# Partition placement of the two batch halves, and the building of the convolution tap matrix and averaging masks on GpSimd

A Trainium2 kernel in raw Bass, reviewed for correctness before it was run.

## The reference

~~~python
import numpy as np
import jax
import jax.numpy as jnp
def _softmax(x, axis=-1):
    return jax.nn.softmax(x, axis=axis)
def _gelu(x):
    return jax.nn.gelu(x, approximate=True)
def _silu(x):
    return jax.nn.silu(x)
def _sigmoid(x):
    return jax.nn.sigmoid(x)
def _layernorm(x, axis=-1, eps=1e-5):
    m = jnp.mean(x, axis=axis, keepdims=True)
    v = jnp.var(x, axis=axis, keepdims=True)
    return (x - m) / jnp.sqrt(v + eps)
def _scatter_add(tgt, idx, src, axis=0):
    return tgt.at[idx].add(src)
def _segment_sum(src, seg, n):
    return jax.ops.segment_sum(src, seg, n)
kernel_name = 'mk_conv_preact_d1_conv_nchw384_624409'
def setup_inputs(seed: int = 0):
    np.random.seed(seed)
    _w = jnp.asarray
    def _rec_inputs():
        import jax
        import jax.numpy as jnp
        _gk = jax.random.key(seed)
        x = -0.0001476 + 0.9999 * jax.random.normal(jax.random.fold_in(_gk, 1), (32, 384, 56, 56), jnp.float32)
        return x
    x = _rec_inputs()
    def _L0_conv_setup():
        import jax, jax.numpy as jnp
        import numpy as np
        B, C, H, W = (32, 384, 56, 56)
        key = jax.random.key(seed)
        k1, k2, k3 = jax.random.split(key, 3)
        x = jax.random.normal(k1, (B, C, H, W), dtype=jnp.float32)
        weight = jax.random.normal(k2, (C, 1, H, 1), dtype=jnp.float32) * 0.02
        bias = jax.random.normal(k3, (C,), dtype=jnp.float32)
        return {'x': x, 'weight': weight, 'bias': bias}
    _L0_conv_all = _L0_conv_setup()
    _L0_conv_in = {k: v for k, v in _L0_conv_all.items() if k in ('weight', 'bias', )}
    del _L0_conv_all
    return {
        "x": x,
        "L0_conv_weight": _L0_conv_in["weight"],
        "L0_conv_bias": _L0_conv_in["bias"],
    }
def reference(x, L0_conv_weight, L0_conv_bias):
    import jax
    import jax.numpy as jnp
    def _L0_conv_ref(x, weight, bias):
        import jax, jax.numpy as jnp
        import numpy as np
        B, C, H, W = (32, 384, 56, 56)
        x_cat = jnp.concatenate([x, x[:, :, :-1, :]], axis=2)
        out = jax.lax.conv_general_dilated(x_cat, weight, window_strides=(1, 1), padding='VALID', dimension_numbers=('NCHW', 'OIHW', 'NCHW'), feature_group_count=x.shape[1])
        return out + bias[None, :, None, None]
    def _gn(v, G=32, eps=1e-5):
        B_, C_, H_, W_ = v.shape
        g = v.reshape(B_, G, C_ // G, H_, W_)
        m = jnp.mean(g, axis=(2, 3, 4), keepdims=True)
        s = jnp.var(g, axis=(2, 3, 4), keepdims=True)
        return ((g - m) / jnp.sqrt(s + eps)).reshape(v.shape)
    def _ln_c(v, eps=1e-6):
        m = jnp.mean(v, axis=1, keepdims=True)
        s = jnp.var(v, axis=1, keepdims=True)
        return (v - m) / jnp.sqrt(s + eps)
    def _ln_t(v, eps=1e-5):
        m = jnp.mean(v, axis=-1, keepdims=True)
        s = jnp.var(v, axis=-1, keepdims=True)
        return (v - m) / jnp.sqrt(s + eps)
    def _to_tokens(v):
        B_, C_, H_, W_ = v.shape
        return v.reshape(B_, C_, H_ * W_).transpose(0, 2, 1)
    def _from_tokens(t, like):
        B_, C_, H_, W_ = like.shape
        return t.transpose(0, 2, 1).reshape(B_, C_, H_, W_)
    x = x + _L0_conv_ref(_gn(x), L0_conv_weight, L0_conv_bias)
    return x
_drawn_inputs = setup_inputs
def setup_inputs(seed=0):
    import zlib
    import numpy as np
    out = dict(_drawn_inputs(seed))
    spreads = {}
    factors = {}
    for name, (base, spread) in spreads.items():
        noise = np.random.default_rng([zlib.crc32(name.encode()), seed]).standard_normal(out[name].shape)
        drawn = base * np.exp(spread * noise) if base else spread * noise
        out[name] = jnp.asarray(drawn.astype(out[name].dtype))
    for name, factor in factors.items():
        out[name] = (out[name] * factor).astype(out[name].dtype)
    return out
~~~

## The kernel before

This version passed the check below.

~~~python
import itertools
from contextlib import ExitStack
import concourse.bass as bass
from concourse import mybir
ALU = mybir.AluOpType
ACT = mybir.ActivationFunctionType
AXIS = mybir.AxisListType
F32 = mybir.dt.float32
B, C, H, W = 32, 384, 56, 56
GROUPS = 32
CG = C // GROUPS
EPS = 1e-5
PAR = 2
P = 128
SIDE = P // PAR
QUARTER = SIDE // 2
LANES = ((4, 5, 6, 3), (0, 1, 2, 3))
SHARED = 3
SPARE_ROWS = ((3, QUARTER), (P - QUARTER + 3, P))
DATA = PAR * H
PIECES = ((0, P, 2, 0), (1, P, 4, 64), (35, 99, 4, 96))
WIDE = (3, P, 4)
WIDE_ROWS = 32
WIDE_SLOTS = (0, 1)
BP = 8
HALVES = 2
CH = CG // HALVES
ROW = CH * W
FREE = BP * ROW
N = BP * W
UNITS = GROUPS * B // (PAR * BP)
PER_GROUP = UNITS // GROUPS
COUNT = CG * H * W
SUBS = HALVES * BP * 2
BLOCK = SIDE * CG
TAPS = PAR * BLOCK
XS = 6
NS = 2
RS = 4
BANKS = 6
KEEP = 4
LEAD_STATS = 3
LEAD_COEF = 2
LEAD_NORM = 1
DVE_CH = (0, 2, 4, 6, 8, 10)
ACT_CH = (1, 3, 5, 7, 9, 11)
def row_of(i):
    q, g, j = i // QUARTER, i % QUARTER // 4, i % 4
    return 8 * LANES[q][j] + g
def is_data(p):
    return not (p % 4 == 3 and any(a <= p < b for a, b in SPARE_ROWS))
def through(channels, u, c):
    return u * len(channels) + sum(k <= c for k in channels)
def build(nc, x, wide, taps, bias, out):
    with ExitStack() as ctx:
        def sb(name, shape):
            return ctx.enter_context(nc.sbuf_tensor(name, shape, F32))
        def psum(name, shape):
            return ctx.enter_context(nc.psum_tensor(name, shape, F32))
        def sem(name):
            return ctx.enter_context(nc.semaphore(name))
        xt = sb("xt", [P, XS, HALVES, FREE])
        xn = sb("xn", [P, NS, HALVES, FREE])
        kept = sb("kept", [P, KEEP, N])
        runs = sb("runs", [P, 2, TAPS])
        bias_all = sb("bias_all", [P, C])
        neg_mean = sb("neg_mean", [P, P])
        avg = sb("avg", [P, P])
        avg_dev = sb("avg_dev", [P, P])
        eps = sb("eps", [P, 1])
        warm = sb("warm", [P, 1])
        three_halves = sb("three_halves", [P, BP])
        st = sb("st", [P, RS, HALVES, BP, 6])
        mpart = sb("mpart", [P, BP, 2])
        msum = sb("msum", [P, RS, BP])
        nmean = sb("nmean", [P, RS, BP])
        dev = sb("dev", [P, RS, SUBS])
        var = sb("var", [P, RS, BP])
        std = sb("std", [P, RS, BP])
        r0 = sb("r0", [P, RS, BP])
        hv = sb("hv", [P, BP])
        newt = sb("newt", [P, BP])
        rstd = sb("rstd", [P, RS, BP])
        shift = sb("shift", [P, RS, BP])
        conv = [psum(f"conv{p}", [P, 512]) for p in range(BANKS)]
        p_mean = psum("p_mean", [P, 512])
        p_var = psum("p_var", [P, 512])
        slot_zeroed = [sem(f"slot_zeroed{s}") for s in range(XS)]
        x_loaded = [[sem(f"x_loaded{s}_{h}") for h in range(HALVES)] for s in range(XS)]
        out_stored = [[sem(f"out_stored{s}_{h}") for h in range(HALVES)] for s in range(XS)]
        taps_loaded = [sem(f"taps_loaded{s}") for s in range(2)]
        bias_loaded = sem("bias_loaded")
        consts_set = sem("consts_set")
        runs_zeroed = sem("runs_zeroed")
        taps_laid = sem("taps_laid")
        pool_link = sem("pool_link")
        stats_ready = sem("stats_ready")
        msum_ready = sem("msum_ready")
        mean_ready = sem("mean_ready")
        nmean_ready = sem("nmean_ready")
        dev_ready = sem("dev_ready")
        pvar_ready = sem("pvar_ready")
        var_ready = sem("var_ready")
        std_ready = sem("std_ready")
        r0_ready = sem("r0_ready")
        coef_ready = sem("coef_ready")
        norm_ready = sem("norm_ready")
        conv_ready = sem("conv_ready")
        dve_taken = sem("dve_taken")
        act_evicted = sem("act_evicted")
        pool_added = sem("pool_added")
        def channel_of(tile, slot, c):
            half = tile[0:P, slot, c // CH, :].rearrange("k (b c w) -> k b c w", b=BP, c=CH)
            return half[:, :, c % CH, :]
        def bias_of(u, c):
            k = u // PER_GROUP * CG + c
            return bias_all[:, k:k + 1]
        def kept_of(u, c):
            return kept[:, (through(ACT_CH, u, c) - 1) % KEEP, :].rearrange("k (b w) -> k b w", b=BP)
        def bank(c):
            return conv[c % BANKS][:, 0:N]
        def bank_bw(c):
            return bank(c).rearrange("k (b w) -> k b w", b=BP)
        block = ctx.enter_context(nc.Block())
        @block.sync
        def _(sp):
            def load(n, h):
                if n >= UNITS:
                    return
                slot = n % XS
                if n >= XS:
                    sp.wait_ge(out_stored[slot][h], 16 * len(PIECES) * (n // XS))
                for a, b, step, row in PIECES[:2]:
                    sp.dma_start(xt[a:b:step, slot, h, :], x[n, row:row + len(range(a, b, step)), h, :]
                                 ).then_inc(x_loaded[slot][h], 16)
                if n in WIDE_SLOTS:
                    a, b, step = WIDE
                    sp.dma_start(xt[a:b:step, slot, h, :], wide[n, :, h, :]).then_inc(x_loaded[slot][h], 16)
                else:
                    a, b, step, row = PIECES[2]
                    sp.dma_start(xt[a:b:step, slot, h, :], x[n, row:DATA, h, :]).then_inc(x_loaded[slot][h], 16)
            def load_taps(g):
                sp.dma_start(runs[0:SIDE, g % 2, 0:BLOCK], taps[g]).then_inc(taps_loaded[g % 2], 16)
            def store(u, h):
                last = (h + 1) * CH - 1
                sp.wait_ge(dve_taken, through(DVE_CH, u, last))
                sp.wait_ge(pool_added, through(ACT_CH, u, last))
                for a, b, step, row in PIECES:
                    sp.dma_start(out[u, row:row + len(range(a, b, step)), h, :], xt[a:b:step, u % XS, h, :]
                                 ).then_inc(out_stored[u % XS][h], 16)
            for h in range(HALVES):
                load(0, h)
            for h in range(HALVES):
                load(1, h)
            sp.wait_ge(runs_zeroed, 1)
            load_taps(0)
            sp.dma_start(bias_all[:], bias).then_inc(bias_loaded, 16)
            for n in range(2, XS):
                sp.wait_ge(slot_zeroed[n], 1)
                for h in range(HALVES):
                    load(n, h)
                if n == 3:
                    load_taps(1)
            for u in range(UNITS):
                for h in range(HALVES):
                    store(u, h)
                    g = u // PER_GROUP + 2
                    if h == 1 and u % PER_GROUP == PER_GROUP - 1 and g < GROUPS:
                        load_taps(g)
                    if u >= 1:
                        load(u - 1 + XS, h)
            for s in range(XS):
                for h in range(HALVES):
                    sp.wait_ge(out_stored[s][h], 16 * len(PIECES) * len(range(s, UNITS, XS)))
        @block.gpsimd
        def _(pool):
            link = itertools.count(1)
            def chained(ins):
                ins.then_inc(pool_link, 1)
                pool.wait_ge(pool_link, next(link))
            part = 1.0 / (H * SUBS // BP)
            for m, value in ((neg_mean, -part), (avg, 1.0 / COUNT), (avg_dev, part)):
                chained(nc.gpsimd.memset(m[:], 0.0))
                for par in range(PAR):
                    side = slice(par * SIDE, (par + 1) * SIDE)
                    chained(nc.gpsimd.memset(m[side, side], value))
                for a, b in SPARE_ROWS:
                    chained(nc.gpsimd.memset(m[:, a:b:4], 0.0))
            nc.gpsimd.memset(three_halves[:], 1.5).then_inc(consts_set, 1)
            pool.wait_ge(consts_set, 2)
            nc.gpsimd.memset(xt[:, 4, :, :], 0.0).then_inc(slot_zeroed[4], 1)
            def add_means(n):
                r = n % RS
                pool.wait_ge(stats_ready, n + 1)
                chained(nc.gpsimd.tensor_tensor(
                    mpart[:], st[:, r, 0, :, :].rearrange("k b (e f) -> k b e f", e=2)[:, :, :, 1],
                    st[:, r, 1, :, :].rearrange("k b (e f) -> k b e f", e=2)[:, :, :, 1], ALU.add))
                nc.gpsimd.tensor_tensor(msum[:, r, :], mpart[:, :, 0], mpart[:, :, 1], ALU.add
                                        ).then_inc(msum_ready, 1)
            def deviations(n):
                r = n % RS
                pool.wait_ge(nmean_ready, n + 1)
                d = dev[:, r, :].rearrange("k (h b e) -> k h b e", h=HALVES, b=BP)
                for h in range(HALVES):
                    means = st[:, r, h, :, :].rearrange("k b (e f) -> k b e f", e=2)[:, :, :, 1]
                    nm = nmean[:, r, :].rearrange("k (b o) -> k b o", o=1).broadcast_to([P, BP, 2])
                    ins = nc.gpsimd.tensor_tensor(d[:, h], means, nm, ALU.add)
                    ins.then_inc(pool_link, 1)
                    top = next(link)
                pool.wait_ge(pool_link, top)
                nc.gpsimd.tensor_tensor(dev[:, r, :], dev[:, r, :], dev[:, r, :], ALU.mult).then_inc(dev_ready, 1)
            def newton(n):
                r = n % RS
                pool.wait_ge(var_ready, n + 1)
                chained(nc.gpsimd.tensor_scalar(hv[:], var[:, r, :], EPS, -0.5, ALU.add, ALU.mult))
                pool.wait_ge(r0_ready, n + 1)
                chained(nc.gpsimd.tensor_tensor(newt[:], r0[:, r, :], r0[:, r, :], ALU.mult))
                chained(nc.gpsimd.tensor_tensor(newt[:], newt[:], hv[:], ALU.mult))
                chained(nc.gpsimd.tensor_tensor(newt[:], newt[:], three_halves[:], ALU.add))
                chained(nc.gpsimd.tensor_tensor(rstd[:, r, :], newt[:], r0[:, r, :], ALU.mult))
                nc.gpsimd.tensor_tensor(shift[:, r, :], nmean[:, r, :], rstd[:, r, :], ALU.mult
                                        ).then_inc(coef_ready, 1)
            def add_x(u, c):
                pool.wait_ge(act_evicted, through(ACT_CH, u, c))
                cell = channel_of(xt, u % XS, c)
                nc.gpsimd.tensor_tensor(cell, cell, kept_of(u, c), ALU.add).then_inc(pool_added, 1)
            for n in range(LEAD_COEF):
                add_means(n)
                deviations(n)
                newton(n)
            add_means(LEAD_COEF)
            nc.gpsimd.memset(xt[:, 5, :, :], 0.0).then_inc(slot_zeroed[5], 1)
            for u in range(UNITS):
                n = u + LEAD_COEF
                add_x(u, ACT_CH[0])
                if n < UNITS:
                    deviations(n)
                for c in ACT_CH[1:4]:
                    add_x(u, c)
                if n < UNITS:
                    newton(n)
                add_x(u, ACT_CH[4])
                if n + 1 < UNITS:
                    add_means(n + 1)
                add_x(u, ACT_CH[5])
        @block.vector
        def _(dve):
            nc.vector.memset(eps[:], EPS).then_inc(consts_set, 1)
            nc.vector.memset(runs[:], 0.0).then_inc(runs_zeroed, 1)
            def stats(n, k0, k1):
                for k in range(k0, k1):
                    h, b = k // BP, k % BP
                    if b == 0:
                        dve.wait_ge(x_loaded[n % XS][h], 16 * len(PIECES) * (n // XS + 1))
                    ins = nc.vector.bn_stats(st[:, n % RS, h, b, :], xt[0:P, n % XS, h, b * ROW:(b + 1) * ROW])
                if k1 == HALVES * BP:
                    ins.then_inc(stats_ready, 1)
            def lay_out(g):
                dve.wait_ge(taps_loaded[g % 2], 16 * (g // 2 + 1))
                src = runs[0:SIDE, g % 2, 0:BLOCK].rearrange("k (t j c) -> k t j c", j=4, c=CG)
                dst = runs[SIDE:P, g % 2, BLOCK:TAPS].rearrange("k (t j c) -> k t j c", j=4, c=CG)
                nc.vector.tensor_copy(dst[:, :, 0:SHARED, :], src[:, :, 0:SHARED, :])
                nc.vector.tensor_copy(dst[:, 0:8, SHARED, :], src[:, 8:16, SHARED, :]).then_inc(taps_laid, 1)
            def add_vars(n):
                dve.wait_ge(pvar_ready, n + 1)
                parts = p_var[:, n % RS * SUBS:(n % RS + 1) * SUBS]
                nc.vector.tensor_reduce(var[:, n % RS, :], parts.rearrange("k (h b e) -> k b h e", h=HALVES, b=BP),
                                        AXIS.XY, ALU.add).then_inc(var_ready, 1)
            def invert(n):
                dve.wait_ge(std_ready, n + 1)
                nc.vector.reciprocal(r0[:, n % RS, :], std[:, n % RS, :]).then_inc(r0_ready, 1)
            def take(u, c):
                dve.wait_ge(conv_ready, u * CG + c + 1)
                cell = channel_of(xt, u % XS, c)
                nc.vector.scalar_tensor_tensor(out=cell, in0=bank_bw(c), scalar=bias_of(u, c), in1=cell,
                                               op0=ALU.add, op1=ALU.add).then_inc(dve_taken, 1)
            ALL = HALVES * BP
            stats(0, 0, ALL)
            stats(1, 0, ALL // 2)
            add_vars(0)
            stats(1, ALL // 2, ALL * 3 // 4)
            invert(0)
            stats(1, ALL * 3 // 4, ALL)
            lay_out(0)
            stats(2, 0, ALL // 2)
            add_vars(1)
            stats(2, ALL // 2, ALL * 3 // 4)
            invert(1)
            stats(2, ALL * 3 // 4, ALL)
            dve.wait_ge(bias_loaded, 16)
            ends = (3, 6, 8, 11, 13, 16)
            for u in range(UNITS):
                for k, c in enumerate(DVE_CH):
                    if u + LEAD_STATS < UNITS:
                        stats(u + LEAD_STATS, ends[k - 1] if k else 0, ends[k])
                    take(u, c)
                    if k == 1 and u % PER_GROUP == PER_GROUP - 1 and u + 1 < UNITS:
                        lay_out((u + 1) // PER_GROUP)
                    if u + LEAD_COEF < UNITS:
                        if k == 3:
                            add_vars(u + LEAD_COEF)
                        if k == 4:
                            invert(u + LEAD_COEF)
        @block.scalar
        def _(act):
            def negmean(n):
                act.wait_ge(mean_ready, n + 1)
                nc.scalar.copy(nmean[:, n % RS, :], p_mean[:, n % RS * BP:(n % RS + 1) * BP]
                               ).then_inc(nmean_ready, 1)
            def root(n):
                act.wait_ge(var_ready, n + 1)
                nc.scalar.activation(std[:, n % RS, :], var[:, n % RS, :], ACT.Sqrt, bias=eps[:, 0:1]
                                     ).then_inc(std_ready, 1)
            def normalize(n, b0, b1):
                if b0 == 0:
                    act.wait_ge(coef_ready, n + 1)
                    if n >= NS:
                        act.wait_ge(conv_ready, (n - NS + 1) * CG)
                for b in range(b0, b1):
                    part = slice(b * ROW, (b + 1) * ROW)
                    ins = nc.scalar.activation(xn[:, n % NS, :, part], xt[0:P, n % XS, :, part], ACT.Identity,
                                               scale=rstd[:, n % RS, b:b + 1], bias=shift[:, n % RS, b:b + 1])
                if b1 == BP:
                    ins.then_inc(norm_ready, 1)
            def evict(u, c):
                act.wait_ge(conv_ready, u * CG + c + 1)
                if through(ACT_CH, u, c) > KEEP:
                    act.wait_ge(pool_added, through(ACT_CH, u, c) - KEEP)
                nc.scalar.activation(kept_of(u, c), bank_bw(c), ACT.Identity, bias=bias_of(u, c)
                                     ).then_inc(act_evicted, 1)
            for n in (2, 3):
                nc.scalar.memzero(xt[:, n, :, :]).then_inc(slot_zeroed[n], 1)
            act.wait_ge(consts_set, 2)
            nc.scalar.activation(warm[:], eps[:], ACT.Sqrt)
            negmean(0)
            root(0)
            negmean(1)
            normalize(0, 0, 2)
            root(1)
            normalize(0, 2, BP)
            act.wait_ge(bias_loaded, 16)
            for u in range(UNITS):
                n, m = u + LEAD_NORM, u + LEAD_COEF
                if n < UNITS:
                    normalize(n, 0, 2)
                evict(u, ACT_CH[0])
                if m < UNITS:
                    negmean(m)
                if n < UNITS:
                    normalize(n, 2, 4)
                evict(u, ACT_CH[1])
                if n < UNITS:
                    normalize(n, 4, 5)
                evict(u, ACT_CH[2])
                if n < UNITS:
                    normalize(n, 5, 7)
                evict(u, ACT_CH[3])
                if m < UNITS:
                    root(m)
                if n < UNITS:
                    normalize(n, 7, BP)
                for c in ACT_CH[4:]:
                    evict(u, c)
        @block.tensor
        def _(pe):
            def mean(n):
                pe.wait_ge(msum_ready, n + 1)
                nc.tensor.matmul(p_mean[:, n % RS * BP:(n % RS + 1) * BP], neg_mean[:], msum[:, n % RS, :],
                                 start=True, stop=True).then_inc(mean_ready, 1)
            def variance(n):
                r = n % RS
                dst = p_var[:, r * SUBS:(r + 1) * SUBS]
                squares = st[:, r].rearrange("k h b (e f) -> k (h b e) f", e=2)[:, :, 2]
                pe.wait_ge(dev_ready, n + 1)
                nc.tensor.matmul(dst, avg[:], squares, start=True, stop=False)
                nc.tensor.matmul(dst, avg_dev[:], dev[:, r, :], start=False, stop=True).then_inc(pvar_ready, 1)
            def convolve(u, c):
                if c == 0:
                    pe.wait_ge(norm_ready, u + 1)
                    if u % PER_GROUP == 0:
                        pe.wait_ge(taps_laid, u // PER_GROUP + 1)
                before = u * CG + c - BANKS
                if before >= 0:
                    v, k = before // CG, before % CG
                    if k in DVE_CH:
                        pe.wait_ge(dve_taken, through(DVE_CH, v, k))
                    else:
                        pe.wait_ge(act_evicted, through(ACT_CH, v, k))
                lay = runs[:, u // PER_GROUP % 2, :].rearrange("k (m c) -> k m c", c=CG)
                nc.tensor.matmul(bank(c), lay[:, :, c], channel_of(xn, u % NS, c), start=True, stop=True
                                 ).then_inc(conv_ready, 1)
            pe.wait_ge(consts_set, 2)
            for n in range(LEAD_COEF):
                mean(n)
                variance(n)
            for u in range(UNITS):
                n = u + LEAD_COEF
                for c in range(CG):
                    convolve(u, c)
                    if n < UNITS:
                        if c == 2:
                            mean(n)
                        if c == 5:
                            variance(n)
def kernel(x, L0_conv_weight, L0_conv_bias):
    import numpy as np
    import concourse.bacc as bacc
    from concourse.bass_utils import run_bass_kernel_spmd
    x = np.asarray(x)
    rows = np.array([row_of(p % SIDE) for a, b, step, _ in PIECES for p in range(a, b, step)])
    sides = np.array([p // SIDE for a, b, step, _ in PIECES for p in range(a, b, step)])
    xs = x.reshape(PER_GROUP, BP, PAR, GROUPS, HALVES, CH, H, W).transpose(3, 0, 2, 6, 4, 1, 5, 7)
    xs = np.ascontiguousarray(xs).reshape(UNITS, PAR, H, HALVES, FREE)
    placed = xs[:, sides, rows]
    held = [is_data(p) for p in range(*WIDE)]
    wide = np.zeros((len(WIDE_SLOTS), WIDE_ROWS, HALVES, FREE), np.float32)
    wide[:, held] = placed[list(WIDE_SLOTS), PIECES[2][3]:]
    w = np.asarray(L0_conv_weight).reshape(GROUPS, CG, H)
    side_rows = np.array([row_of(i) for i in range(SIDE)])
    lag = (side_rows[:, None] - side_rows[None, :]) % H
    ws = np.take(w, lag, axis=2).transpose(0, 2, 3, 1)
    ws = np.where(np.array([is_data(i) for i in range(SIDE)])[:, None], ws, np.float32(0))
    ws = np.ascontiguousarray(ws).reshape(GROUPS, SIDE, BLOCK)
    bs = np.zeros((P, C), np.float32)
    bs[[is_data(p) for p in range(P)]] = np.asarray(L0_conv_bias)
    nc = bacc.Bacc("TRN2", target_bir_lowering=False, num_devices=1)
    arrays = {"x": placed, "wide": wide, "taps": ws, "bias": bs}
    aps = [nc.dram_tensor(k, a.shape, F32, kind="ExternalInput").ap() for k, a in arrays.items()]
    out = nc.dram_tensor("out", (UNITS, DATA, HALVES, FREE), F32, kind="ExternalOutput").ap()
    build(nc, *aps, out)
    got = run_bass_kernel_spmd(nc, [arrays], core_ids=[0]).results[0]["out"]
    y = np.empty((UNITS, PAR, H, HALVES, FREE), np.float32)
    y[:, sides, rows] = got
    got = y.reshape(GROUPS, PER_GROUP, PAR, H, HALVES, BP, CH, W).transpose(1, 5, 2, 0, 4, 6, 3, 7)
    return np.ascontiguousarray(got).reshape(B, C, H, W)
~~~

## The change

The two image halves no longer own partitions 0–63 and 64–127. One fills the two inner quadrants, and the other takes the outer quadrants plus every fourth partition of quadrant 1. DMA now brings in the inner tap block and the few rows that reach outwards. GpSimd derives the outer quadrants' taps with four whole-quadrant copies per group, which takes that copying off VectorE. The averaging matrices are built from a parity flag per partition instead of from rectangular memsets.

~~~diff
--- before.py
+++ after.py
@@ -11,13 +11,14 @@
 CG = C // GROUPS
 EPS = 1e-5
 PAR = 2
 P = 128
-SIDE = P // PAR
-QUARTER = SIDE // 2
-LANES = ((4, 5, 6, 3), (0, 1, 2, 3))
-SHARED = 3
-SPARE_ROWS = ((3, QUARTER), (P - QUARTER + 3, P))
+QUARTER = 32
+GAP = None
+LANES = (((GAP, GAP, GAP, GAP), (0, 1, 2, GAP), (3, 4, 5, 6), (GAP, GAP, GAP, GAP)),
+         ((0, 1, 2, GAP), (GAP, GAP, GAP, 6), (GAP, GAP, GAP, GAP), (3, 4, 5, GAP)))
+INNER = slice(QUARTER, 3 * QUARTER)
+LAST_ODD = (35, 64, 4)
 DATA = PAR * H
 PIECES = ((0, P, 2, 0), (1, P, 4, 64), (35, 99, 4, 96))
 WIDE = (3, P, 4)
 WIDE_ROWS = 32
@@ -31,10 +32,13 @@
 UNITS = GROUPS * B // (PAR * BP)
 PER_GROUP = UNITS // GROUPS
 COUNT = CG * H * W
 SUBS = HALVES * BP * 2
-BLOCK = SIDE * CG
-TAPS = PAR * BLOCK
+TAPS = P * CG
+INNER_ROWS = 2 * QUARTER
+INNER_TAPS = INNER_ROWS * CG
+ODD_ROWS = 8
+COPIES = 4
 XS = 6
 NS = 2
 RS = 4
 BANKS = 6
@@ -43,16 +47,17 @@
 LEAD_COEF = 2
 LEAD_NORM = 1
 DVE_CH = (0, 2, 4, 6, 8, 10)
 ACT_CH = (1, 3, 5, 7, 9, 11)
-def row_of(i):
-    q, g, j = i // QUARTER, i % QUARTER // 4, i % 4
-    return 8 * LANES[q][j] + g
-def is_data(p):
-    return not (p % 4 == 3 and any(a <= p < b for a, b in SPARE_ROWS))
+def place(p):
+    q, g, j = p // QUARTER, p % QUARTER // 4, p % 4
+    for par in range(PAR):
+        if LANES[par][q][j] is not GAP:
+            return par, 8 * LANES[par][q][j] + g
+    return None
 def through(channels, u, c):
     return u * len(channels) + sum(k <= c for k in channels)
-def build(nc, x, wide, taps, bias, out):
+def build(nc, x, wide, inner_taps, outer_taps, bias, out):
     with ExitStack() as ctx:
         def sb(name, shape):
             return ctx.enter_context(nc.sbuf_tensor(name, shape, F32))
         def psum(name, shape):
@@ -66,8 +71,12 @@
         bias_all = sb("bias_all", [P, C])
         neg_mean = sb("neg_mean", [P, P])
         avg = sb("avg", [P, P])
         avg_dev = sb("avg_dev", [P, P])
+        spots = sb("spots", [P, ODD_ROWS])
+        is_odd = sb("is_odd", [P, 1])
+        is_even = sb("is_even", [P, 1])
+        same = sb("same", [P, P])
         eps = sb("eps", [P, 1])
         warm = sb("warm", [P, 1])
         three_halves = sb("three_halves", [P, BP])
         st = sb("st", [P, RS, HALVES, BP, 6])
@@ -87,9 +96,10 @@
         p_var = psum("p_var", [P, 512])
         slot_zeroed = [sem(f"slot_zeroed{s}") for s in range(XS)]
         x_loaded = [[sem(f"x_loaded{s}_{h}") for h in range(HALVES)] for s in range(XS)]
         out_stored = [[sem(f"out_stored{s}_{h}") for h in range(HALVES)] for s in range(XS)]
-        taps_loaded = [sem(f"taps_loaded{s}") for s in range(2)]
+        inner_loaded = [sem(f"inner_loaded{s}") for s in range(2)]
+        outer_loaded = [sem(f"outer_loaded{s}") for s in range(2)]
         bias_loaded = sem("bias_loaded")
         consts_set = sem("consts_set")
         runs_zeroed = sem("runs_zeroed")
         taps_laid = sem("taps_laid")
@@ -139,9 +149,13 @@
                 else:
                     a, b, step, row = PIECES[2]
                     sp.dma_start(xt[a:b:step, slot, h, :], x[n, row:DATA, h, :]).then_inc(x_loaded[slot][h], 16)
             def load_taps(g):
-                sp.dma_start(runs[0:SIDE, g % 2, 0:BLOCK], taps[g]).then_inc(taps_loaded[g % 2], 16)
+                a, b, step = LAST_ODD
+                sp.dma_start(runs[INNER, g % 2, QUARTER * CG:QUARTER * CG + INNER_TAPS], inner_taps[g]
+                             ).then_inc(inner_loaded[g % 2], 16)
+                outer = runs[a:b:step, g % 2, :].rearrange("k (r t) -> k r t", r=4)[:, 0:4:3, :]
+                sp.dma_start(outer, outer_taps[g]).then_inc(outer_loaded[g % 2], 16)
             def store(u, h):
                 last = (h + 1) * CH - 1
                 sp.wait_ge(dve_taken, through(DVE_CH, u, last))
                 sp.wait_ge(pool_added, through(ACT_CH, u, last))
@@ -177,16 +191,31 @@
             link = itertools.count(1)
             def chained(ins):
                 ins.then_inc(pool_link, 1)
                 pool.wait_ge(pool_link, next(link))
+            first, _, step = LAST_ODD
+            chained(nc.gpsimd.memset(spots[:], 0.0))
+            chained(nc.gpsimd.affine_select(out=spots[:], in_=spots[:], compare_op=ALU.not_equal, fill=1.0,
+                                            base=-first, pattern=[[-step, ODD_ROWS]], channel_multiplier=1))
+            for n in (4, 2, 1):
+                chained(nc.gpsimd.tensor_tensor(spots[:, 0:n], spots[:, 0:n], spots[:, n:2 * n], ALU.add))
+            chained(nc.gpsimd.memset(is_odd[:], 0.0))
+            for q in (0, 3):
+                chained(nc.gpsimd.memset(is_odd[q * QUARTER:(q + 1) * QUARTER, :], 1.0))
+            chained(nc.gpsimd.tensor_tensor(is_odd[:], is_odd[:], spots[:, 0:1], ALU.add))
+            chained(nc.gpsimd.tensor_scalar(is_even[:], is_odd[:], -1.0, 1.0, ALU.mult, ALU.add))
+            chained(nc.gpsimd.memset(same[:], 0.0))
+            for par, flag in ((0, is_even), (1, is_odd)):
+                for q in range(4):
+                    held = [j for j in range(4) if LANES[par][q][j] is not GAP]
+                    if held:
+                        lo, width = held[0], len(held)
+                        cols = same[:, q * QUARTER:(q + 1) * QUARTER].rearrange("k (g j) -> k g j", j=4)
+                        wide_flag = flag[:].rearrange("k (g j) -> k g j", j=1).broadcast_to([P, 8, width])
+                        chained(nc.gpsimd.tensor_copy(cols[:, :, lo:lo + width], wide_flag))
             part = 1.0 / (H * SUBS // BP)
             for m, value in ((neg_mean, -part), (avg, 1.0 / COUNT), (avg_dev, part)):
-                chained(nc.gpsimd.memset(m[:], 0.0))
-                for par in range(PAR):
-                    side = slice(par * SIDE, (par + 1) * SIDE)
-                    chained(nc.gpsimd.memset(m[side, side], value))
-                for a, b in SPARE_ROWS:
-                    chained(nc.gpsimd.memset(m[:, a:b:4], 0.0))
+                chained(nc.gpsimd.tensor_scalar(m[:], same[:], value, None, ALU.mult))
             nc.gpsimd.memset(three_halves[:], 1.5).then_inc(consts_set, 1)
             pool.wait_ge(consts_set, 2)
             nc.gpsimd.memset(xt[:, 4, :, :], 0.0).then_inc(slot_zeroed[4], 1)
             def add_means(n):
@@ -219,8 +248,18 @@
                 chained(nc.gpsimd.tensor_tensor(newt[:], newt[:], three_halves[:], ALU.add))
                 chained(nc.gpsimd.tensor_tensor(rstd[:, r, :], newt[:], r0[:, r, :], ALU.mult))
                 nc.gpsimd.tensor_tensor(shift[:, r, :], nmean[:, r, :], rstd[:, r, :], ALU.mult
                                         ).then_inc(coef_ready, 1)
+            def lay_out(g, q):
+                src = runs[q * QUARTER:(q + 1) * QUARTER, g % 2, :].rearrange("k (r t c) -> k r t c", r=4, c=4 * CG)
+                at = (0, 3)[q - 1] * QUARTER
+                dst = runs[at:at + QUARTER, g % 2, :].rearrange("k (r t c) -> k r t c", r=4, c=4 * CG)
+                done = COPIES * g + COPIES // 2 * (q - 1)
+                pool.wait_ge(inner_loaded[g % 2], 16 * (g // 2 + 1))
+                nc.gpsimd.tensor_copy(dst[:, 0:4:3, :, 0:3 * CG], src[:, 1:3, :, 0:3 * CG]).then_inc(taps_laid, 1)
+                pool.wait_ge(taps_laid, done + 1)
+                nc.gpsimd.tensor_copy(dst[:, 1, :, 3 * CG:4 * CG], src[:, 2, :, 3 * CG:4 * CG]).then_inc(taps_laid, 1)
+                pool.wait_ge(taps_laid, done + 2)
             def add_x(u, c):
                 pool.wait_ge(act_evicted, through(ACT_CH, u, c))
                 cell = channel_of(xt, u % XS, c)
                 nc.gpsimd.tensor_tensor(cell, cell, kept_of(u, c), ALU.add).then_inc(pool_added, 1)
@@ -228,16 +267,27 @@
                 add_means(n)
                 deviations(n)
                 newton(n)
             add_means(LEAD_COEF)
+            pool.wait_ge(msum_ready, LEAD_COEF + 1)
+            lay_out(0, 1)
+            lay_out(0, 2)
             nc.gpsimd.memset(xt[:, 5, :, :], 0.0).then_inc(slot_zeroed[5], 1)
             for u in range(UNITS):
                 n = u + LEAD_COEF
                 add_x(u, ACT_CH[0])
                 if n < UNITS:
                     deviations(n)
-                for c in ACT_CH[1:4]:
-                    add_x(u, c)
+                next_group = u % PER_GROUP == PER_GROUP - 1 and u + 1 < UNITS
+                add_x(u, ACT_CH[1])
+                if next_group:
+                    pool.wait_ge(pool_added, through(ACT_CH, u, ACT_CH[1]))
+                    lay_out((u + 1) // PER_GROUP, 1)
+                add_x(u, ACT_CH[2])
+                if next_group:
+                    pool.wait_ge(pool_added, through(ACT_CH, u, ACT_CH[2]))
+                    lay_out((u + 1) // PER_GROUP, 2)
+                add_x(u, ACT_CH[3])
                 if n < UNITS:
                     newton(n)
                 add_x(u, ACT_CH[4])
                 if n + 1 < UNITS:
@@ -254,14 +304,8 @@
                         dve.wait_ge(x_loaded[n % XS][h], 16 * len(PIECES) * (n // XS + 1))
                     ins = nc.vector.bn_stats(st[:, n % RS, h, b, :], xt[0:P, n % XS, h, b * ROW:(b + 1) * ROW])
                 if k1 == HALVES * BP:
                     ins.then_inc(stats_ready, 1)
-            def lay_out(g):
-                dve.wait_ge(taps_loaded[g % 2], 16 * (g // 2 + 1))
-                src = runs[0:SIDE, g % 2, 0:BLOCK].rearrange("k (t j c) -> k t j c", j=4, c=CG)
-                dst = runs[SIDE:P, g % 2, BLOCK:TAPS].rearrange("k (t j c) -> k t j c", j=4, c=CG)
-                nc.vector.tensor_copy(dst[:, :, 0:SHARED, :], src[:, :, 0:SHARED, :])
-                nc.vector.tensor_copy(dst[:, 0:8, SHARED, :], src[:, 8:16, SHARED, :]).then_inc(taps_laid, 1)
             def add_vars(n):
                 dve.wait_ge(pvar_ready, n + 1)
                 parts = p_var[:, n % RS * SUBS:(n % RS + 1) * SUBS]
                 nc.vector.tensor_reduce(var[:, n % RS, :], parts.rearrange("k (h b e) -> k b h e", h=HALVES, b=BP),
@@ -280,9 +324,8 @@
             add_vars(0)
             stats(1, ALL // 2, ALL * 3 // 4)
             invert(0)
             stats(1, ALL * 3 // 4, ALL)
-            lay_out(0)
             stats(2, 0, ALL // 2)
             add_vars(1)
             stats(2, ALL // 2, ALL * 3 // 4)
             invert(1)
@@ -293,10 +336,8 @@
                 for k, c in enumerate(DVE_CH):
                     if u + LEAD_STATS < UNITS:
                         stats(u + LEAD_STATS, ends[k - 1] if k else 0, ends[k])
                     take(u, c)
-                    if k == 1 and u % PER_GROUP == PER_GROUP - 1 and u + 1 < UNITS:
-                        lay_out((u + 1) // PER_GROUP)
                     if u + LEAD_COEF < UNITS:
                         if k == 3:
                             add_vars(u + LEAD_COEF)
                         if k == 4:
@@ -377,9 +418,11 @@
             def convolve(u, c):
                 if c == 0:
                     pe.wait_ge(norm_ready, u + 1)
                     if u % PER_GROUP == 0:
-                        pe.wait_ge(taps_laid, u // PER_GROUP + 1)
+                        g = u // PER_GROUP
+                        pe.wait_ge(taps_laid, COPIES * (g + 1))
+                        pe.wait_ge(outer_loaded[g % 2], 16 * (g // 2 + 1))
                 before = u * CG + c - BANKS
                 if before >= 0:
                     v, k = before // CG, before % CG
                     if k in DVE_CH:
@@ -406,26 +449,32 @@
     import numpy as np
     import concourse.bacc as bacc
     from concourse.bass_utils import run_bass_kernel_spmd
     x = np.asarray(x)
-    rows = np.array([row_of(p % SIDE) for a, b, step, _ in PIECES for p in range(a, b, step)])
-    sides = np.array([p // SIDE for a, b, step, _ in PIECES for p in range(a, b, step)])
+    places = [place(p) for p in range(P)]
+    held = [p for a, b, step, _ in PIECES for p in range(a, b, step)]
+    sides = np.array([places[p][0] for p in held])
+    rows = np.array([places[p][1] for p in held])
     xs = x.reshape(PER_GROUP, BP, PAR, GROUPS, HALVES, CH, H, W).transpose(3, 0, 2, 6, 4, 1, 5, 7)
     xs = np.ascontiguousarray(xs).reshape(UNITS, PAR, H, HALVES, FREE)
     placed = xs[:, sides, rows]
-    held = [is_data(p) for p in range(*WIDE)]
+    full = [places[p] is not None for p in range(*WIDE)]
     wide = np.zeros((len(WIDE_SLOTS), WIDE_ROWS, HALVES, FREE), np.float32)
-    wide[:, held] = placed[list(WIDE_SLOTS), PIECES[2][3]:]
+    wide[:, full] = placed[list(WIDE_SLOTS), PIECES[2][3]:]
     w = np.asarray(L0_conv_weight).reshape(GROUPS, CG, H)
-    side_rows = np.array([row_of(i) for i in range(SIDE)])
-    lag = (side_rows[:, None] - side_rows[None, :]) % H
-    ws = np.take(w, lag, axis=2).transpose(0, 2, 3, 1)
-    ws = np.where(np.array([is_data(i) for i in range(SIDE)])[:, None], ws, np.float32(0))
-    ws = np.ascontiguousarray(ws).reshape(GROUPS, SIDE, BLOCK)
+    ws = np.zeros((GROUPS, P, P, CG), np.float32)
+    for par in range(PAR):
+        at = np.array([p for p in range(P) if places[p] and places[p][0] == par])
+        row = np.array([places[p][1] for p in at])
+        lag = (row[:, None] - row[None, :]) % H
+        ws[:, at[:, None], at[None, :]] = np.take(w, lag, axis=2).transpose(0, 2, 3, 1)
+    inner = np.ascontiguousarray(ws[:, INNER, INNER]).reshape(GROUPS, INNER_ROWS, INNER_TAPS)
+    outer = ws[:, slice(*LAST_ODD)].reshape(GROUPS, ODD_ROWS, 4, QUARTER * CG)[:, :, [0, 3]]
+    outer = np.ascontiguousarray(outer)
     bs = np.zeros((P, C), np.float32)
-    bs[[is_data(p) for p in range(P)]] = np.asarray(L0_conv_bias)
+    bs[held] = np.asarray(L0_conv_bias)
     nc = bacc.Bacc("TRN2", target_bir_lowering=False, num_devices=1)
-    arrays = {"x": placed, "wide": wide, "taps": ws, "bias": bs}
+    arrays = {"x": placed, "wide": wide, "inner_taps": inner, "outer_taps": outer, "bias": bs}
     aps = [nc.dram_tensor(k, a.shape, F32, kind="ExternalInput").ap() for k, a in arrays.items()]
     out = nc.dram_tensor("out", (UNITS, DATA, HALVES, FREE), F32, kind="ExternalOutput").ap()
     build(nc, *aps, out)
     got = run_bass_kernel_spmd(nc, [arrays], core_ids=[0]).results[0]["out"]
~~~

## The check

The check is the build for the chip, then a run in the instruction-level simulator with its race detector on. The run must end, and the outputs must be finite and agree with the reference within bounds. The ways it can end:

A. it passes
B. a data race: two accesses to the same memory (SBUF, PSUM or DRAM) that nothing orders, a PSUM bank conflict among them
C. a semaphore race: a wait that different increments can meet, or an increment or clear that is not ordered with a wait and can change what the wait sees
D. deadlock or hang: instructions wait on each other for ever, whether the build finds the cycle, the simulator stops, or the run times out
E. NaN or inf turns up in an output or on the way
F. wrong values: finite, but they differ from the reference by more than the check allows
G. a read of memory that was never written or still holds another tile's data, or an access out of bounds
H. the build refuses the kernel: no space, an operand or instruction that the hardware rules do not allow, or a check of the builder such as low-precision accumulation
I. the chip stops the program with an error

## The review, before the run

**Placement.** `LANES` gives par 0 lanes 0–2 in q1 and 3–6 in q2. Par 1 gets lanes 0–2 in q0, lane 6 at q1 j=3, and lanes 3–5 in q3. That is 56 rows each. The gaps are partitions 3..31 and 99..127 in steps of 4, as before, so `PIECES` and `WIDE` still fit. `places[p]` is never None for a partition in `held`.

**Tap matrix.**
- The inner DMA fills rows 32–95, columns 384–1151, which covers all of par 0 and lane 6 of par 1 to itself.
- The outer DMA fills rows 35,39..63 (8 rows) at r=0 and r=3, which is lane 6 of par 1 to the outer outputs. The shapes are [8, 2, 384] on both sides.
- `lay_out` copies r=1,2 to r=0,3 for j=0..2 (`0:3 * CG`), then r=2 j=3 to r=1 j=3. Lanes 0–2, 3–5 and 6 land on the matching par 1 outputs.
- Rows copied from 35,39.. hold zeros there, because par 1 inputs do not reach par 0 outputs.
- Rows 99,103.. receive lane 6 taps that are not zero, so this is a doubtful place. It needs `xn` to be zero on those partitions.
- Output columns at j=3 of r=0 and r=3 stay zero, since the copies stop at `3 * CG` and `outer` carries zeros. `bias` and the `same` columns are zero there too. So `nmean` and `shift` are 0, `xt` stays 0 and the product is 0.

**Masks.** `affine_select` with base −35 and pattern `[[-4, 8]]` puts ones at p=35+4i. The 4, 2, 1 additions gather them into column 0. `is_odd` is then q0, q3 and lane 6, and `is_even` is its complement. Spare rows count as odd but hold zero statistics. Every step is `chained`, and `consts_set` is raised after the chain.

**Ordering on `runs`.**
- DVE's memset precedes the Pool copies through `runs_zeroed`, SP, the DMA, then `pool.wait_ge(inner_loaded[g % 2], ...)`. The `xt` spare rows already rely on the same kind of chain.
- The inner and outer DMAs have separate semaphores and disjoint bytes. Pool reads only r=1,2, so an outer load still in flight does no harm.
- PE waits for `COPIES * (g + 1)` and for `outer_loaded`. Inner data reaches PE through Pool's own wait.
- `done` is 4g for q=1 and 4g+2 for q=2. The copies raise the count to 4g+1 through 4g+4, each one waited on, and PE needs 4g+4.
- Reuse by `lay_out(g+1)`: it follows `add_x(u, 3)` in the last unit of group g. That implies `conv_ready` past convolve(u, 3), so PE has finished group g−1 in that slot.
- Reuse by `load_taps(g+2)`: it follows `store(u, 1)` of group g's last unit. That waits for `pool_added` through channel 11, hence for PE's last matmul of group g and Pool's earlier copies.

**Deadlock.** At the start, `load_taps(0)` needs only `runs_zeroed`. `lay_out(0, ...)` comes after `add_means(2)`, whose `stats_ready` no longer involves taps. `slot_zeroed[5]` comes later, but nothing before it needs slot 5. In the loop, `deviations(n)` runs before the copies, so `variance` is never held by them. Load g+1 was issued two units earlier.

**Pool cores.** The Trainium skill's GPSIMD Engine Reference says consecutive Pool instructions do not order the Q7 cores. Each cross-quadrant copy is preceded by a wait on the previous Pool completion (`msum_ready` 3, or `pool_added` 6u+2 and 6u+3) and followed by a wait on its own. The copies read DMA data only.

**Space and rules.** The new tensors add about 550 bytes to about 198 KB per partition. Compute operands start at 0, 32, 64 or 96 with 32 rows, or span all 128. The copies have at most three free dimensions. No use of `SIDE`, `BLOCK` or `SPARE_ROWS` remains.

**Least trust:** the Pool `tensor_copy` between quadrants in `lay_out`, as regards what the builder and the race detector accept.

A 86%, B 4%, C 2%, D 2%, E 0.5%, F 2%, G 0.5%, H 2.5%, I 0.5%.

Forecast: A

## The result

The version passed the check.

## An earlier try

An earlier version of this change failed with a data race:

~~~text
RaceCondition: Single-core race (core 0)
WRITE(runs) without proper synchronization with prior op WRITE(runs) that updates taps_loaded0 to 16, but this WRITE only waited on taps_loaded0 >= 0. Both are SDMA packets (numbered per (queue, engine) ring, over the whole run, in the order their producers registered them): prior is packets on HWDGE queue of SP (qSPDynamicHW) engines 0,1,2,3,4,5,6,7,8,9,10,11,12,13,14,15 (#12 on engine 0); current is packets on HWDGE queue of SP (qSPDynamicHW) engines 0,1,2,3,4,5,6,7 (#13 on engine 0): same ring (engine 0), but no packet from #12 up to (not including) #13 carries DMB or WB, and a bit on the l [cut]
Prior Instruction I-65 :  SP DMACopy wait:S[runs_zeroed]>=1 out=[dt.float32@runs_set+98688:[[3072, 64], [1, 768]]] in=[dt.float32@even_taps_set:[[768, 64], [1, 768]]] queue=qSPDynamicHW mode=Copy oob_is_err=True cce_op=AluOpType.bypass single_packet=False ant_dge_precooked=False  update:S[taps_loaded0]+=16
[cut]
~~~

From that version to this one:

~~~diff
--- before.py
+++ after.py
@@ -16,7 +16,7 @@
 GAP = None
 LANES = (((GAP, GAP, GAP, GAP), (0, 1, 2, GAP), (3, 4, 5, 6), (GAP, GAP, GAP, GAP)),
          ((0, 1, 2, GAP), (GAP, GAP, GAP, 6), (GAP, GAP, GAP, GAP), (3, 4, 5, GAP)))
-EVEN = slice(QUARTER, 3 * QUARTER)
+INNER = slice(QUARTER, 3 * QUARTER)
 LAST_ODD = (35, 64, 4)
 DATA = PAR * H
 PIECES = ((0, P, 2, 0), (1, P, 4, 64), (35, 99, 4, 96))
@@ -34,8 +34,8 @@
 COUNT = CG * H * W
 SUBS = HALVES * BP * 2
 TAPS = P * CG
-EVEN_ROWS = 2 * QUARTER
-EVEN_TAPS = EVEN_ROWS * CG
+INNER_ROWS = 2 * QUARTER
+INNER_TAPS = INNER_ROWS * CG
 ODD_ROWS = 8
 COPIES = 4
 XS = 6
@@ -56,7 +56,7 @@
     return None
 def through(channels, u, c):
     return u * len(channels) + sum(k <= c for k in channels)
-def build(nc, x, wide, even_taps, odd_taps, bias, out):
+def build(nc, x, wide, inner_taps, outer_taps, bias, out):
     with ExitStack() as ctx:
         def sb(name, shape):
             return ctx.enter_context(nc.sbuf_tensor(name, shape, F32))
@@ -97,8 +97,8 @@
         slot_zeroed = [sem(f"slot_zeroed{s}") for s in range(XS)]
         x_loaded = [[sem(f"x_loaded{s}_{h}") for h in range(HALVES)] for s in range(XS)]
         out_stored = [[sem(f"out_stored{s}_{h}") for h in range(HALVES)] for s in range(XS)]
-        taps_loaded = [sem(f"taps_loaded{s}") for s in range(2)]
-        odd_loaded = [sem(f"odd_loaded{s}") for s in range(2)]
+        inner_loaded = [sem(f"inner_loaded{s}") for s in range(2)]
+        outer_loaded = [sem(f"outer_loaded{s}") for s in range(2)]
         bias_loaded = sem("bias_loaded")
         consts_set = sem("consts_set")
         runs_zeroed = sem("runs_zeroed")
@@ -151,9 +151,10 @@
                     sp.dma_start(xt[a:b:step, slot, h, :], x[n, row:DATA, h, :]).then_inc(x_loaded[slot][h], 16)
             def load_taps(g):
                 a, b, step = LAST_ODD
-                sp.dma_start(runs[EVEN, g % 2, QUARTER * CG:QUARTER * CG + EVEN_TAPS], even_taps[g]
-                             ).then_inc(taps_loaded[g % 2], 16)
-                sp.dma_start(runs[a:b:step, g % 2, :], odd_taps[g]).then_inc(odd_loaded[g % 2], 16)
+                sp.dma_start(runs[INNER, g % 2, QUARTER * CG:QUARTER * CG + INNER_TAPS], inner_taps[g]
+                             ).then_inc(inner_loaded[g % 2], 16)
+                outer = runs[a:b:step, g % 2, :].rearrange("k (r t) -> k r t", r=4)[:, 0:4:3, :]
+                sp.dma_start(outer, outer_taps[g]).then_inc(outer_loaded[g % 2], 16)
             def store(u, h):
                 last = (h + 1) * CH - 1
                 sp.wait_ge(dve_taken, through(DVE_CH, u, last))
@@ -249,13 +250,15 @@
                 nc.gpsimd.tensor_tensor(shift[:, r, :], nmean[:, r, :], rstd[:, r, :], ALU.mult
                                         ).then_inc(coef_ready, 1)
             def lay_out(g, q):
-                if q == 1:
-                    pool.wait_ge(taps_loaded[g % 2], 16 * (g // 2 + 1))
                 src = runs[q * QUARTER:(q + 1) * QUARTER, g % 2, :].rearrange("k (r t c) -> k r t c", r=4, c=4 * CG)
                 at = (0, 3)[q - 1] * QUARTER
                 dst = runs[at:at + QUARTER, g % 2, :].rearrange("k (r t c) -> k r t c", r=4, c=4 * CG)
+                done = COPIES * g + COPIES // 2 * (q - 1)
+                pool.wait_ge(inner_loaded[g % 2], 16 * (g // 2 + 1))
                 nc.gpsimd.tensor_copy(dst[:, 0:4:3, :, 0:3 * CG], src[:, 1:3, :, 0:3 * CG]).then_inc(taps_laid, 1)
+                pool.wait_ge(taps_laid, done + 1)
                 nc.gpsimd.tensor_copy(dst[:, 1, :, 3 * CG:4 * CG], src[:, 2, :, 3 * CG:4 * CG]).then_inc(taps_laid, 1)
+                pool.wait_ge(taps_laid, done + 2)
             def add_x(u, c):
                 pool.wait_ge(act_evicted, through(ACT_CH, u, c))
                 cell = channel_of(xt, u % XS, c)
@@ -265,6 +268,7 @@
                 deviations(n)
                 newton(n)
             add_means(LEAD_COEF)
+            pool.wait_ge(msum_ready, LEAD_COEF + 1)
             lay_out(0, 1)
             lay_out(0, 2)
             nc.gpsimd.memset(xt[:, 5, :, :], 0.0).then_inc(slot_zeroed[5], 1)
@@ -276,9 +280,11 @@
                 next_group = u % PER_GROUP == PER_GROUP - 1 and u + 1 < UNITS
                 add_x(u, ACT_CH[1])
                 if next_group:
+                    pool.wait_ge(pool_added, through(ACT_CH, u, ACT_CH[1]))
                     lay_out((u + 1) // PER_GROUP, 1)
                 add_x(u, ACT_CH[2])
                 if next_group:
+                    pool.wait_ge(pool_added, through(ACT_CH, u, ACT_CH[2]))
                     lay_out((u + 1) // PER_GROUP, 2)
                 add_x(u, ACT_CH[3])
                 if n < UNITS:
@@ -415,7 +421,7 @@
                     if u % PER_GROUP == 0:
                         g = u // PER_GROUP
                         pe.wait_ge(taps_laid, COPIES * (g + 1))
-                        pe.wait_ge(odd_loaded[g % 2], 16 * (g // 2 + 1))
+                        pe.wait_ge(outer_loaded[g % 2], 16 * (g // 2 + 1))
                 before = u * CG + c - BANKS
                 if before >= 0:
                     v, k = before // CG, before % CG
@@ -461,13 +467,13 @@
         row = np.array([places[p][1] for p in at])
         lag = (row[:, None] - row[None, :]) % H
         ws[:, at[:, None], at[None, :]] = np.take(w, lag, axis=2).transpose(0, 2, 3, 1)
-    evens = np.where(np.array([pl is not None and pl[0] == 0 for pl in places])[None, :, None, None], ws, 0)
-    evens = np.ascontiguousarray(evens[:, EVEN, EVEN]).reshape(GROUPS, EVEN_ROWS, EVEN_TAPS)
-    odds = np.ascontiguousarray(ws[:, slice(*LAST_ODD)]).reshape(GROUPS, ODD_ROWS, TAPS)
+    inner = np.ascontiguousarray(ws[:, INNER, INNER]).reshape(GROUPS, INNER_ROWS, INNER_TAPS)
+    outer = ws[:, slice(*LAST_ODD)].reshape(GROUPS, ODD_ROWS, 4, QUARTER * CG)[:, :, [0, 3]]
+    outer = np.ascontiguousarray(outer)
     bs = np.zeros((P, C), np.float32)
     bs[held] = np.asarray(L0_conv_bias)
     nc = bacc.Bacc("TRN2", target_bir_lowering=False, num_devices=1)
-    arrays = {"x": placed, "wide": wide, "even_taps": evens, "odd_taps": odds, "bias": bs}
+    arrays = {"x": placed, "wide": wide, "inner_taps": inner, "outer_taps": outer, "bias": bs}
     aps = [nc.dram_tensor(k, a.shape, F32, kind="ExternalInput").ap() for k, a in arrays.items()]
     out = nc.dram_tensor("out", (UNITS, DATA, HALVES, FREE), F32, kind="ExternalOutput").ap()
     build(nc, *aps, out)
~~~

## Which parts matter

Each of these was run through the same check:

- the change without its part at lines 232 to 239 (from `nc.gpsimd.memset(xt[:, 5, :, :], 0.0).then_inc(slot_zeroed[5], 1)`) of the kernel before: deadlocked ("DeadlockException: Deadlock detected! / simulate(): machine quiescent with 37 timeline(s) still parked — deadlock: /   core 0 I-1369: parked on SemWait { wait: SyncWait { sync_type: semaphore, id: 152, ant_name: Some("act_evicted"), wait_mode: sem_ge_imm, wait_value: Some(1), wait_reg: None }, receive_overhead_ns: 35 }")

## Why

**Inner against outer load.** `load_taps` issues two DMAs from SP with no wait between them. `inner_taps` fills partitions 32–95, columns 384–1151 of a slot. The second goes to partitions 35, 39, …, 63. The view `.rearrange("k (r t) -> k r t", r=4)[:, 0:4:3, :]` confines it to r=0 and r=3, which are columns 0–383 and 1152–1535. No byte is named twice, so no order is needed.

The earlier try shows the slip. There the second DMA wrote `runs[a:b:step, g % 2, :]`, the whole row, so eight partitions overlapped the first in columns 384–1151. The race detector reported a write on `runs` that had only waited for `taps_loaded0 >= 0`. The prior write in the report starts at element 98688, which is 32 × 3072 + 384, and has 64 rows of 768.

Being on one SP queue did not help. The Trainium skill's "DMA: Bandwidth & Descriptors" says two DMAs on one engine and queue are not ordered in their writes. In that try `evens` also held zeros in the par 1 rows. Had the first write landed last, it would have wiped the taps from lane 6 to itself (consequence not run). Now `inner` is cut from the unmasked `ws`, so those taps arrive once.

**Outer load against the Pool copies.** `lay_out` waits only for `inner_loaded`, yet partitions 35…63 are in its q=1 source. It reads r=1 and r=2 (`src[:, 1:3, ...]`, `src[:, 2, ...]`), and the outer DMA writes r=0 and r=3. With the earlier whole-row write these reads could also have met a load in flight. The report, which is cut, does not show that pair.

**Copies against TensorE.** Four copies per group raise `taps_laid`, and `convolve` waits for `COPIES * (g + 1)` and for `outer_loaded`. Only Pool raises `taps_laid`, and the `done + 1` and `done + 2` waits run through 4g+1 … 4g+4.

The run without the part at lines 232 to 239 removes both the start-up and the in-loop `lay_out` calls, and VectorE's copies are already gone. `taps_laid` then stays at 0. In code order:
- TensorE stops in `convolve(0, 0)`, before any convolution raises `conv_ready`.
- ScalarE's `evict(0, 1)` needs `conv_ready` 2.
- Pool's `add_x(0, 1)` needs `act_evicted` 1, which is the parked wait printed.

The TensorE and ScalarE links are read from the code. This is starvation rather than a cycle, and it shows that the calls are what feeds TensorE.

**Slot reuse.** `PER_GROUP` is 2. `lay_out(g+1)` runs in unit 2g+1 after `add_x(u, 3)`, whose wait on `act_evicted` implies that TensorE has finished group g−1, the slot's last reader. `load_taps(g+2)` follows `store(u, 1)` of group g's last unit, which waits for `dve_taken` and `pool_added` through its last channels.

**Spare partitions.** Rows 99, 103, … receive nonzero lane 6 taps, because the q=2 copy takes whole quadrants. They multiply zeros. `same` has zero columns there, so `nmean` and `shift` are 0. `xt` starts at zero and receives zero convolution and zero bias. Widening the first copy to all four j would also fill the spare output columns of r=3 in rows that hold data, and put nonzero data into `xt` at partitions 99, 103, … (not run).

**Not settled.** The fix also added the waits on `msum_ready`, `pool_added` and `taps_laid`, and repeated the `inner_loaded` wait for q=2. No run removes any of these alone. The copies read only DMA-written bytes and write disjoint ones, so the code shows no data hazard between Pool instructions that they close.

## On a chip

The simulator pass does not show how a GpSimd `tensor_copy` whose output starts in a different quadrant from its input behaves on a chip. The Trainium skill's "GPSIMD Engine Reference" says each core works on its native 16 partitions for `tensor_tensor` and `iota`, and nothing shown measures this cross-quadrant copy.

## The review in hindsight

The forecast was right. The deciding step was "The inner and outer DMAs have separate semaphores and disjoint bytes. Pool reads only r=1,2, so an outer load still in flight does no harm." That is exactly the place where the earlier try raced, and the numbers behind it stand under the tap matrix: columns 384–1151 against r=0 and r=3.

The semaphore count of 4g+1 to 4g+4 against `COPIES * (g + 1)` agrees with the run that lost the `lay_out` calls and starved. The zero argument for rows 99, 103, … was also worked through instead of being taken on trust.

The ranking is open to question. The least trust went to the Pool copies between quadrants. The two DMAs into the same partitions, issued back to back, got one line, although only the column split keeps them apart.

## What to carry to other kernels

When one load is split into two DMAs, write out the partition and column ranges of both and intersect them; one queue does not order their writes, and an overlap with no completion wait between them is a race even if the second is meant to overwrite the first. Check also what a consumer reads while it waits on only one of the two semaphores. When work moves to another engine, confirm that the new engine raises the same semaphore often enough for every wait, because a missing producer can show up as a stall on some other engine's semaphore.
